# Flamingo two-layer block: gated cross-attention, quantised feed-forward and routed mixture of experts

A Trainium2 kernel in raw Bass, and a series of changes to it. Each change is traced through the code, then its result is given.

The kernel gives each engine one program in a block and orders the programs only with semaphores. TensorE forms products and transposes in the eight banks of `ps`; ScalarE takes the high part or the activation out of PSUM, and VectorE takes the low part, the layer norms, the routing and the residual additions into `xr`. The sync engine loads weights and stores the output, and GpSimd splits weights and scales the softmax. Attention runs over heads with the units of `STEP` sharing four banks, while banks 4 to 7 accumulate its output. The last stage runs a shared expert and then the routed experts, whose sum accumulates in banks 0 and 1 while banks 4 to 7 hold the `up` products in two pairs.

## The inputs

The reference program's inputs, by name, type and shape:

~~~text
x: float32 [4, 256, 256]
itok_BxS_13_99985: int32 [4, 256]
ctx_2048: float32 [4, 256, 256]
g_xattn: float32 [2]
g_ffn: float32 [2]
L0_ffn_w_gate: float32 [1024, 256]
L0_ffn_w_up: float32 [1024, 256]
L0_ffn_w_down: float32 [256, 1024]
L1_xattn_Wq: float32 [256, 2048]
L1_xattn_Wk: float32 [256, 2048]
L1_xattn_Wv: float32 [256, 2048]
L1_xattn_Wo: float32 [2048, 256]
L1_ffn_gate_w: float32 [32, 256]
L1_ffn_gate_bias: float32 [32]
L1_ffn_fc1_w: float32 [128, 256]
L1_ffn_fc2_w: float32 [256, 128]
L1_ffn_w1: float32 [32, 128, 128]
L1_ffn_w2: float32 [32, 128, 128]
L1_ffn_shared_up_w: float32 [512, 256]
L1_ffn_shared_down_w: float32 [256, 512]
~~~

## The kernel

This version passes the check below. Parts that the changes do not touch are left out, as marked.

~~~python
import concourse.bass as bass
from concourse import mybir
from contextlib import ExitStack
def flamingo_two_layer_kernel(nc, x, ids, ctx_t, g_xattn, g_ffn, w_gate_t, w_up_t, w_down_t,
                              w_qkv, w_o, gate_w_t, gate_bias, fc1_t, fc2_t, w1_t, w2_t,
                              shared_up_t, shared_down_t, consts, cw_scratch, out, batches):
    F32, F32R, BF16, I32 = mybir.dt.float32, mybir.dt.float32r, mybir.dt.bfloat16, mybir.dt.int32
    ALU, ACT, AX = mybir.AluOpType, mybir.ActivationFunctionType, mybir.AxisListType
    P = 128
    T, D = x.shape
    NB = batches
    S = T // NB
    NT = T // P
    DC = D // P
    NG = 2
    GN = NT // NG
    GT = T // NG
    INTER = w_gate_t.shape[1]
    IC = INTER // P
    NH = w_qkv.shape[0]
    E = gate_w_t.shape[1]
    NGRP, TOPG, TOPK = 4, 2, 8
    EG = E // NGRP
    SI = shared_up_t.shape[1]
    SC = SI // P
    LN_EPS, Q_EPS = 1e-5, 1e-5
    ROUTED_SCALE = 2.5
    TOK_PER_EXPERT = 12500 // NB
    ROUND = 12582912.0
    RSQRT_GUESS = float(0x5F3759DF - 2**31)
    QK_SCALE = float(P) ** -0.5
    W_COUNT = float(INTER * D)
    ctx = ExitStack()
    with ctx:
        def sb(name, shape, dt=F32, where=None):
            return (where or ctx).enter_context(nc.sbuf_tensor(name, shape, dt))
        def sem(name):
            return ctx.enter_context(nc.semaphore(name))
        xr = sb("xr", [P, NT, D])
        h = sb("h", [P, NT, D])
        hT_hi = sb("hT_hi", [P, DC, T], F32R)
        hT_lo = sb("hT_lo", [P, DC, T], F32R)
        cT_hi = sb("cT_hi", [P, DC, NB * S], F32R)
        cT_lo = sb("cT_lo", [P, DC, NB * S], F32R)
        cst = sb("cst", [P, 2, P])
        ident, had = cst[:, 0, :], cst[:, 1, :]
        ones = sb("ones", [P, P])
        zeros = sb("zeros", [P, 512], F32R)
        gl = sb("gl", [P, 4])
        tg = sb("tg", [P, 4])
        st = sb("st", [P, NT, 6])
        mv = sb("mv", [P, NT, 2])
# ... lines 53 to 160 left out
        ps = ctx.enter_context(nc.psum_tensor("ps", [P, 8, 512], F32))
# ... lines 162 to 192 left out
        y2_cleared, y2_part, y2_filled, y2_taken = sem("y2_cleared"), sem("y2_part"), sem("y2_filled"), sem("y2_taken")
        su_hi_done, su_split = sem("su_hi_done"), sem("su_split")
        logit_filled, sc_done = sem("logit_filled"), sem("sc_done")
        xl_filled, xl_hi_done, xl_done = sem("xl_filled"), sem("xl_hi_done"), sem("xl_done")
        su_filled, su_relu, su_taken = sem("su_filled"), sem("su_relu"), sem("su_taken")
        y3_filled, y3_taken = sem("y3_filled"), sem("y3_taken")
        cw_ready, cwT_filled, cwT_done = sem("cw_ready"), sem("cwT_filled"), sem("cwT_done")
        w1_split = sem("w1_split")
        up_filled, relu_done, wa_done, e_z_done, down_done = (
            sem("up_filled"), sem("relu_done"), sem("wa_done"), sem("e_z_done"), sem("down_done"))
        yl_done, y4_filled, y4_taken = sem("yl_done"), sem("y4_filled"), sem("y4_taken")
        block = ctx.enter_context(nc.Block())
        STEP = ["S0", "Q0", "S1", "Q1", "S2", "K0", "S3", "T0",
                "K1", "T1", "V0", "T2", "V1", "T3", "O0", "O1"]
        FIRST = ["K0", "K1", "V0", "V1", "Q0", "Q1"]
        LAST = [u for u in STEP if u[0] not in "QKV"]
        SPLIT = [u for u in STEP if u[0] != "S"]
        SPLIT_LAST = [u for u in LAST if u[0] != "S"]
        BANK = {u: p % 4 for p, u in enumerate(STEP)}
        FIRST_BANK = {u: p % 4 for p, u in enumerate(FIRST)}
        def filled(i, u, units=STEP):
            return len(FIRST) + len(STEP) * i + units.index(u) + 1
        def split(i, u, units=SPLIT):
            return len(FIRST) + len(SPLIT) * i + units.index(u) + 1
        Y3_BANK = [0, 1, 3, 4]
        @block.sync
        def _(sp):
            sp.dma_start(xr[:, 0:GN, :], x[0:GT, :].rearrange("(n p) d -> p n d", p=P)).then_inc(ld_x[0], 16)
            sp.dma_start(cst[:, :, :], consts).then_inc(ld_const, 16)
            sp.dma_start(cT_raw[:, :, :], ctx_t.rearrange("(c p) n -> p c n", p=P)).then_inc(ld_ctx, 16)
            sp.dma_start(xr[:, GN:NT, :], x[GT:T, :].rearrange("(n p) d -> p n d", p=P)).then_inc(ld_x[1], 16)
            sp.dma_start(ids_row[:, :], ids.rearrange("(a t) -> a t", a=1).broadcast_to([P, T])).then_inc(ld_ids, 16)
            sp.dma_start(ids_col[:, :], ids.rearrange("(n p) -> p n", p=P),
                         allow_slow_non_contiguous=True).then_inc(ld_ids, 16)
            sp.dma_start(gl[:, 0:2], g_xattn.rearrange("(a t) -> a t", a=1).broadcast_to([P, 2])).then_inc(ld_gates, 16)
            sp.dma_start(gl[:, 2:4], g_ffn.rearrange("(a t) -> a t", a=1).broadcast_to([P, 2])).then_inc(ld_gates, 16)
            for i, (w, c) in enumerate(((w_gate_t, DC), (w_up_t, DC), (w_down_t, IC))):
                sp.dma_start(wraw[i][:, :].rearrange("p (c n) -> p c n", c=c),
                             w.rearrange("(c p) n -> p c n", p=P)).then_inc(ld_w[i], 16)
            for i in range(2):
                sp.dma_start(wqkv_raw[i][:, :, :, :], w_qkv[i]).then_inc(ld_qkv[i], 16)
                sp.dma_start(wo_raw[i][:, :], w_o[i]).then_inc(ld_wo[i], 16)
            sp.dma_start(fc1_raw[:, :, :], fc1_t.rearrange("(c p) n -> p c n", p=P)).then_inc(ld_small, 16)
            sp.dma_start(gw_raw[:, :, :], gate_w_t.rearrange("(c p) n -> p c n", p=P)).then_inc(ld_small, 16)
            sp.dma_start(fc2[:, :], fc2_t).then_inc(ld_small, 16)
            sp.dma_start(gbias[:, :], gate_bias.rearrange("(a t) -> a t", a=1).broadcast_to([P, E])).then_inc(ld_small, 16)
            with sp.Fori(0, NH // 2 - 1) as i:
                for b in range(2):
                    sp.wait_ge(qkv_split, i * 2 + b + 1)
                    sp.dma_start(wqkv_raw[b][:, :, :, :], w_qkv[i * 2 + (b + 2)]).then_inc(ld_qkv[b], 16)
                    sp.wait_ge(wo_split, i * 2 + b + 1)
                    sp.dma_start(wo_raw[b][:, :], w_o[i * 2 + (b + 2)]).then_inc(ld_wo[b], 16)
            sp.wait_ge(y2_filled, 4)
            sp.dma_start(su_raw[:, :, :], shared_up_t.rearrange("(c p) n -> p c n", p=P)).then_inc(ld_shared, 16)
            sp.dma_start(sd[:, :, :], shared_down_t.rearrange("(c p) n -> p c n", p=P)).then_inc(ld_shared, 16)
            for i in range(2):
                sp.dma_start(w1_raw[i][:, :, :], w1_t[2 * i:2 * i + 2].rearrange("e p n -> p e n")).then_inc(ld_w1[i], 16)
                sp.dma_start(w2[i][:, :, :], w2_t[2 * i:2 * i + 2].rearrange("e p n -> p e n")).then_inc(ld_w2[i], 16)
            sp.wait_ge(cwT_done, 1)
            for n in range(NT):
                sp.dma_start(cw_scratch[:, n * P:(n + 1) * P],
                             cwT[(n % GN) * E:(n % GN + 1) * E, (n // GN) * P:(n // GN + 1) * P]).then_inc(cw_stored, 16)
            sp.wait_ge(cw_stored, 16 * NT)
            for j in range(4):
                sp.dma_start(cw_row[j][:, :], cw_scratch[j:j + 1, :].broadcast_to([P, T])).then_inc(ld_cw[j], 16)
            with sp.Fori(0, E // 4 - 1) as i:
                for j in range(4):
                    sp.wait_ge(wa_done, i * 4 + j + 1)
                    sp.dma_start(cw_row[j][:, :], cw_scratch[bass.ds(i * 4 + (j + 4), 1), :].broadcast_to([P, T])).then_inc(ld_cw[j], 16)
                    if j % 2:
                        b = j // 2
                        sp.wait_ge(w1_split, i * 2 + b + 1)
                        sp.dma_start(w1_raw[b][:, :, :], w1_t[bass.ds(i * 4 + (2 * b + 4), 2)].rearrange("e p n -> p e n")).then_inc(ld_w1[b], 16)
                        sp.wait_ge(down_done, i * 4 + j + 1)
                        sp.dma_start(w2[b][:, :, :], w2_t[bass.ds(i * 4 + (2 * b + 4), 2)].rearrange("e p n -> p e n")).then_inc(ld_w2[b], 16)
            for g in range(NG):
                sp.wait_ge(y4_taken, GN * (g + 1))
                sp.dma_start(out[g * GT:(g + 1) * GT, :].rearrange("(n p) d -> p n d", p=P),
                             xr[:, g * GN:(g + 1) * GN, :]).then_inc(out_stored, 16)
            sp.wait_ge(out_stored, 16 * NG)
        @block.gpsimd
        def _(pool):
            steps = [0]
            def own(ins):
                steps[0] += 1
                ins.then_inc(pool_step, 1)
                pool.wait_ge(pool_step, steps[0])
            nc.gpsimd.memset(ones[:, :], 1.0).then_inc(set_up, 1)
            nc.gpsimd.memset(zeros[:, :].bitcast(F32), 0.0).then_inc(set_up, 1)
            def high(dst, src):
                return nc.gpsimd.tensor_tensor(dst, src, zeros[:, 0:1].bitcast(F32).to_broadcast([P, src.shape[1]]), ALU.add)
# ... lines 284 to 314 left out
            def clip_q2(g):
                for j in range(GN):
                    n = g * GN + j
                    pool.wait_ge(q2_done, n + 1)
                    nc.gpsimd.tensor_scalar(q2[:, j % 2, :], q2[:, j % 2, :], ROUND + 127.0, ROUND - 128.0,
                                            ALU.min, ALU.max).then_inc(q2_clipped, 1)
            fly_diffs(0)
            clip_q2(0)
            fly_diffs(1)
            clip_q2(1)
            def attend(i):
                for b in range(NB):
                    pool.wait_ge(rsum_done, i * NB + b + 1)
                    nc.gpsimd.tensor_tensor(probs[:, b, :, :], probs[:, b, :, :],
                                            rsum[:, b, :].unsqueeze(2).to_broadcast([P, 2, S]), ALU.mult).then_inc(probs_done, 1)
# ... lines 330 to 361 left out
            def split_w1(b, landed, count):
                pool.wait_ge(ld_w1[b], landed)
                high(w1_hi[b][:, :, :].rearrange("p e n -> p (e n)"), w1_raw[b][:, :, :].rearrange("p e n -> p (e n)")).then_inc(pool_step, 1)
                pool.wait_ge(pool_step, count)
                nc.gpsimd.tensor_tensor(w1_lo[b][:, :, :], w1_raw[b][:, :, :], w1_hi[b][:, :, :].bitcast(F32),
                                        ALU.subtract).then_inc(w1_split, 1)
# ... lines 368 to 375 left out
        def _(act):
            act.wait_ge(ld_gates, 32)
            nc.scalar.activation(tg[:, :], gl[:, :], ACT.Tanh).then_inc(tanh_done, 1)
            def norm_hi(k, g, bank):
                act.wait_ge(hT_filled, k * NG + g + 1)
                nc.scalar.activation(hT_hi[:, :, g * GT:(g + 1) * GT], ps[:, bank:bank + 2, :], ACT.Copy).then_inc(hT_hi_done, 1)
            act.wait_ge(ld_ctx, 16)
            nc.scalar.activation(cT_hi[:, :, :], cT_raw[:, :, :], ACT.Copy).then_inc(ctx_hi_done, 1)
            for g in range(NG):
                norm_hi(0, g, 0)
            for g in range(NG):
                act.wait_ge(a_filled, NB * g + 1)
                nc.scalar.activation(a_sel[:, g, :, :], ps[:, 2:4, :], ACT.Copy).then_inc(a_first_copied, 1)
                act.wait_ge(a_taken, (NB - 1) * (g + 1))
                nc.scalar.activation(a_silu[:, :, :], a_sel[:, g, :, :], ACT.Silu).then_inc(a_silu_done, 1)
                act.wait_ge(z_ready, g + 1)
                nc.scalar.activation(z_hi[:, g, :, :], a_sel[:, g, :, :], ACT.Copy).then_inc(z_hi_done, 1)
            def gate_silus(g):
                act.wait_ge(sB_filled, g + 1)
                act.wait_ge(wscale_done, 1)
                nc.scalar.activation(sB[:, :], ps[:, 4, :], ACT.Copy, scale=wmean[:, 0:1]).then_inc(sB_done, 1)
                for c in range(IC):
                    act.wait_ge(gs_done, IC * g + c + 1)
                    if IC * g + c >= 2:
                        act.wait_ge(gu_taken, IC * g + c - 1)
                    nc.scalar.activation(gate_silu[:, c % 2, :], gate_s[:, c % 2, :], ACT.Silu).then_inc(silu_done, 1)
            def quant_steps(g):
                for j in range(GN + 1):
                    if j < GN:
                        n = g * GN + j
                        act.wait_ge(s2_ready, n + 1)
                        if n >= 2:
                            act.wait_ge(q2T_filled, n - 1)
                        b = 6 * (j % 2)
                        nc.scalar.activation(q2[:, j % 2, :], ps[:, b:b + 2, :], ACT.Copy,
                                             scale=am2[:, j % 2, 2:3], bias=ROUND).then_inc(q2_done, 1)
                    if j:
                        n = g * GN + j - 1
                        act.wait_ge(q2T_filled, n + 1)
                        if n >= 2:
                            act.wait_ge(y1_filled, n - 1)
                        b = 2 + 2 * ((j - 1) % 2)
                        nc.scalar.activation(q2T[:, (j - 1) % 2, :, :], ps[:, b:b + 2, :], ACT.Copy, bias=-ROUND).then_inc(q2T_done, 1)
            gate_silus(0)
            gate_silus(1)
# ... lines 421 to 424 left out
            def unit_dst(kind, half, par):
                if kind == "Q":
                    return qT_hi[par][:, half * GT:(half + 1) * GT], QK_SCALE
                if kind == "K":
                    return kT_hi[par][:, half * GT:(half + 1) * GT], 1.0
                if kind == "V":
                    return v_hi[par][:, half * GN:(half + 1) * GN, :], 1.0
                if kind == "T":
                    return pT_hi[:, half, :, :], 1.0
                return oT_hi[:, half * GT:(half + 1) * GT], 1.0
            def high_part(u, bank, par, at):
                act.wait_ge(unit_filled, at)
                dst, scale = unit_dst(u[0], int(u[1]), par)
                nc.scalar.activation(dst, ps[:, bank, :], ACT.Copy, scale=scale).then_inc(hi_done, 1)
            def attend(i, par, units=STEP):
                for u in units:
                    if u[0] == "S":
                        b = int(u[1])
                        act.wait_ge(max_done, i * NB + b + 1)
                        for t in range(2):
                            last = nc.scalar.activation(probs[:, b, t, :], ps[:, BANK[u], t * S:(t + 1) * S], ACT.Exp,
                                                        bias=nmax[:, b, t:t + 1], accum_out=esum[:, b, t:t + 1])
                        last.then_inc(exp_done, 1)
                    else:
                        p = 1 - par if u[0] in "QKV" else par
                        high_part(u, BANK[u], p, filled(i, u, units))
            for n, u in enumerate(FIRST):
                high_part(u, FIRST_BANK[u], 0, n + 1)
            with act.Fori(0, NH // 2 - 1) as i:
                for par in range(2):
                    attend(i * 2 + par, par)
            attend(NH - 2, 0)
            attend(NH - 1, 1, LAST)
            for g in range(NG):
                norm_hi(2, g, 0)
                act.wait_ge(logit_filled, g + 1)
                nc.scalar.activation(sc[:, g * GN:(g + 1) * GN, :],
                                     ps[:, 2, g * GN * E:(g + 1) * GN * E].rearrange("p (n e) -> p n e", e=E),
                                     ACT.Sigmoid).then_inc(sc_done, 1)
                act.wait_ge(xl_filled, g + 1)
                nc.scalar.activation(xl_hi[:, g * GT:(g + 1) * GT], ps[:, 3, :], ACT.Copy).then_inc(xl_hi_done, 1)
            for n in range(NG * SC):
                act.wait_ge(su_filled, n + 1)
                nc.scalar.activation(s_relu[:, n % 2, :], ps[:, 4 + n % SC, :], ACT.Relu).then_inc(su_relu, 1)
                act.wait_ge(su_relu, n + 1)
                nc.scalar.activation(s_act[:, n % SC, n // SC * GT:(n // SC + 1) * GT], s_relu[:, n % 2, :], ACT.Square)\
                    .then_inc(su_taken, 1)
            act.wait_ge(cwT_filled, 1)
            nc.scalar.activation(cwT[:, :], ps[:, 2, 0:NG * P], ACT.Copy).then_inc(cwT_done, 1)
            def expert(e, j, first):
                act.wait_ge(up_filled, e + (j + 1))
                if not (first and j < 2):
                    act.wait_ge(e_z_done, e + (j - 1))
                nc.scalar.activation(e_relu[j % 2][:, :], ps[:, 4 + 2 * (j % 2):6 + 2 * (j % 2), :], ACT.Relu).then_inc(relu_done, 1)
            for j in range(4):
                expert(0, j, True)
            with act.Fori(1, E // 4) as i:
                for j in range(4):
                    expert(i * 4, j, False)
            act.wait_ge(down_done, E)
            nc.scalar.activation(yl[:, :], ps[:, 0:2, :], ACT.Copy).then_inc(yl_done, 1)
        @block.vector
        def _(dve):
            steps = [0]
            V = nc.vector
            def own(ins):
                steps[0] += 1
                ins.then_inc(dve_step, 1)
                dve.wait_ge(dve_step, steps[0])
            def norm(g):
                t0, t1 = g * GN, (g + 1) * GN
                for n in range(t0, t1):
                    last = V.bn_stats(st[:, n, :], xr[:, n, :])
                own(last)
                for n in range(t0, t1):
                    last = V.bn_aggr(mv[:, n, :], st[:, n, :])
                own(last)
                v, y, t = ln_v[:, t0:t1], ln_y[:, t0:t1], ln_t[:, t0:t1]
                own(V.tensor_scalar(v, mv[:, t0:t1, 1], LN_EPS, None, ALU.add))
                own(V.tensor_scalar(ln_i[:, t0:t1], v.bitcast(I32), 1, None, ALU.logical_shift_right))
                own(V.tensor_scalar(y.bitcast(I32), ln_i[:, t0:t1], -1.0, RSQRT_GUESS, ALU.mult, ALU.add))
                for _ in range(3):
                    own(V.scalar_tensor_tensor(t, y, 0.5, y, ALU.mult, ALU.mult))
                    own(V.tensor_tensor(t, t, v, ALU.mult))
                    own(V.scalar_tensor_tensor(y, t, 1.5, y, ALU.subtract, ALU.mult))
                for n in range(t0, t1):
                    last = V.tensor_scalar(h[:, n, :], xr[:, n, :], mv[:, n, 0:1], ln_y[:, n:n + 1], ALU.subtract, ALU.mult)
                return last
            def norm_lo(k, g, bank):
                dve.wait_ge(hT_hi_done, k * NG + g + 1)
                s = slice(g * GT, (g + 1) * GT)
                V.tensor_tensor(hT_lo[:, :, s], ps[:, bank:bank + 2, :], hT_hi[:, :, s].bitcast(F32), ALU.subtract).then_inc(hT_done, 1)
            for g in range(NG):
                dve.wait_ge(ld_x[g], 16)
# ... lines 519 to 523 left out
            for e in range(1, NB):
                V.tensor_scalar(ge_row[:, e - 1, :], ids_row[:, :], float(e * TOK_PER_EXPERT), None, ALU.is_ge)
                last = V.tensor_scalar(ge_col[:, e - 1, :], ids_col[:, :], float(e * TOK_PER_EXPERT), None, ALU.is_ge)
            own(last)
            norm_lo(0, 1, 0)
# ... lines 529 to 532 left out
            dve.wait_ge(tanh_done, 1)
            own(V.tensor_scalar(tgm[:, :, :], tgm[:, :, :], tg[:, 0:1], None, ALU.mult))
            for g in range(NG):
                s = slice(g * GT, (g + 1) * GT)
                for e in range(1, NB):
                    dve.wait_ge(a_filled, NB * g + e + 1)
# ... lines 539 to 554 left out
            def add_experts(g):
                for n in range(g * GN, (g + 1) * GN):
                    dve.wait_ge(y0_filled, n + 1)
                    for e in range(NB):
                        b = (6 if n % 2 == 0 else 0) + e // 2
                        ins = V.scalar_tensor_tensor(xr[:, n, :], ps[:, b, (e % 2) * D:(e % 2 + 1) * D], tgm[:, e, n:n + 1],
                                                     xr[:, n, :], ALU.mult, ALU.add)
                        if e < NB - 1:
                            own(ins)
                    ins.then_inc(y0_taken, 1)
                dve.wait_ge(y0_taken, (g + 1) * GN)
            def quantise(g):
# ... lines 567 to 576 left out
                own(last)
                V.tensor_scalar(qtok[:, :, :], qtok[:, :, :], ROUND + 127.0, ROUND - 128.0, ALU.min, ALU.max).then_inc(q1_ready, 1)
                own(V.tensor_scalar(am_c[:, s], am[:, s], 1.0 / 128.0, None, ALU.mult))
                if g:
# ... lines 581 to 653 left out
            def low_part(u, bank, par, at):
                dve.wait_ge(hi_done, at)
                kind, half = u[0], int(u[1])
                s, n = slice(half * GT, (half + 1) * GT), slice(half * GN, (half + 1) * GN)
                src = ps[:, bank, :]
                if kind == "Q":
                    ins = V.scalar_tensor_tensor(qT_lo[par][:, s], src, QK_SCALE, qT_hi[par][:, s].bitcast(F32),
                                                 ALU.mult, ALU.subtract)
                elif kind == "K":
                    ins = V.tensor_tensor(kT_lo[par][:, s], src, kT_hi[par][:, s].bitcast(F32), ALU.subtract)
                elif kind == "V":
                    ins = V.tensor_tensor(v_lo[par][:, n, :].rearrange("p n d -> p (n d)"), src,
                                          v_hi[par][:, n, :].rearrange("p n d -> p (n d)").bitcast(F32), ALU.subtract)
                elif kind == "T":
                    ins = V.tensor_tensor(pT_lo[:, half, :, :].rearrange("p c q -> p (c q)"), src,
                                          pT_hi[:, half, :, :].rearrange("p c q -> p (c q)").bitcast(F32), ALU.subtract)
                else:
                    ins = V.tensor_tensor(oT_lo[:, s], src, oT_hi[:, s].bitcast(F32), ALU.subtract)
                ins.then_inc(lo_done, 1)
            def attend(i, par, units=STEP, splits=SPLIT):
                for p, u in enumerate(units):
                    if u[0] == "S":
                        b = int(u[1])
                        dve.wait_ge(unit_filled, filled(i, u, units))
                        V.tensor_reduce(nmax[:, b, :], ps[:, BANK[u], :].rearrange("p (t k) -> p t k", t=2), AX.X, ALU.max,
                                        negate=True).then_inc(max_done, 1)
                        if b:
                            inverse_sum(i, b - 1)
                    else:
                        low_part(u, BANK[u], 1 - par if u[0] in "QKV" else par, split(i, u, splits))
                    if u == "T0":
                        inverse_sum(i, NB - 1)
            def inverse_sum(i, b):
                dve.wait_ge(exp_done, i * NB + b + 1)
                V.reciprocal(rsum[:, b, :], esum[:, b, :]).then_inc(rsum_done, 1)
            for n, u in enumerate(FIRST):
                low_part(u, FIRST_BANK[u], 0, n + 1)
            with dve.Fori(0, NH // 2 - 1) as i:
                for par in range(2):
                    attend(i * 2 + par, par)
            attend(NH - 2, 0)
            attend(NH - 1, 1, LAST, SPLIT_LAST)
            for g in range(NG):
                for n in range(g * GN, (g + 1) * GN):
                    dve.wait_ge(y2_filled, n // 2 + 1)
                    last = V.scalar_tensor_tensor(xr[:, n, :], ps[:, 4 + n // 2, (n % 2) * D:(n % 2 + 1) * D], tg[:, 1:2],
                                                  xr[:, n, :], ALU.mult, ALU.add).then_inc(y2_taken, 1)
                dve.wait_ge(y2_taken, (g + 1) * GN)
                norm(g).then_inc(h_ready, 1)
            for g in range(NG):
                norm_lo(2, g, 0)
                dve.wait_ge(xl_hi_done, g + 1)
                V.tensor_tensor(xl_lo[:, g * GT:(g + 1) * GT], ps[:, 3, :], xl_hi[:, g * GT:(g + 1) * GT].bitcast(F32),
                                ALU.subtract).then_inc(xl_done, 1)
            dve.wait_ge(sc_done, NG)
            dve.wait_ge(ld_small, 64)
            own(V.tensor_tensor(sbias[:, :, :], sc[:, :, :],
                                gbias[:, :].unsqueeze(1).to_broadcast([P, NT, E]), ALU.add))
            for n in range(NT):
                for q in range(NGRP):
                    last = V.max(gtop[:, n * NGRP + q, :], sbias[:, n, q * EG:(q + 1) * EG])
            own(last)
            own(V.tensor_tensor(gscore[:, :, :].rearrange("p n q -> p (n q)"), gtop[:, :, 0], gtop[:, :, 1], ALU.add))
# ... lines 717 to 725 left out
            V.memset(masked[:, :, :], -3.0e38)
            own(V.tensor_scalar(gmask[:, :, :], grank[:, :, :], float(TOPG), None, ALU.is_lt))
            own(V.tensor_copy(gmask8[:, :, :].rearrange("p n (q k) -> p (n q) k", k=EG),
                              gmask[:, :, :].rearrange("p n q -> p (n q)").unsqueeze(2).to_broadcast([P, NT * NGRP, EG])))
            own(V.copy_predicated(masked[:, :, :], gmask8[:, :, :], sbias[:, :, :]))
            for n in range(NT):
                last = V.max(top8[:, n, :], masked[:, n, :])
            own(last)
            for n in range(NT):
                last = V.match_replace(left[:, n, :], top8[:, n, :], masked[:, n, :], -3.4e38)
            own(last)
            own(V.tensor_tensor(sel[:, :, :], masked[:, :, :], left[:, :, :], ALU.not_equal))
            own(V.tensor_tensor(wsel[:, :, :], sel[:, :, :], sc[:, :, :], ALU.mult))
            own(V.tensor_reduce(wden[:, :], wsel[:, :, :], AX.X, ALU.add))
            own(V.reciprocal(wden[:, :], wden[:, :]))
            own(V.tensor_scalar(wden[:, :], wden[:, :], ROUTED_SCALE, None, ALU.mult))
            V.tensor_tensor(cw[:, :, :], wsel[:, :, :], wden[:, :].unsqueeze(2).to_broadcast([P, NT, E]), ALU.mult)\
                .then_inc(cw_ready, 1)
            for n in range(NT):
                dve.wait_ge(y3_filled, n // 2 + 1)
                V.scalar_tensor_tensor(xr[:, n, :], ps[:, Y3_BANK[n // 2], (n % 2) * D:(n % 2 + 1) * D], tg[:, 3:4], xr[:, n, :],
                                       ALU.mult, ALU.add).then_inc(y3_taken, 1)
            def expert(e, j, landed, first):
                up = ps[:, 4 + 2 * (j % 2):6 + 2 * (j % 2), :].rearrange("p b t -> p (b t)")
                dve.wait_ge(relu_done, e + (j + 1))
                dve.wait_ge(ld_cw[j], landed)
                V.scalar_tensor_tensor(e_wa[j % 2][:, :], up, 0.0, cw_row[j][:, :], ALU.max, ALU.mult).then_inc(wa_done, 1)
                dve.wait_ge(wa_done, e + (j + 1))
                if not (first and j < 2):
                    dve.wait_ge(down_done, e + (j - 1))
                V.tensor_tensor(e_z[j % 2][:, :], e_wa[j % 2][:, :], e_relu[j % 2][:, :], ALU.mult).then_inc(e_z_done, 1)
            for j in range(4):
                expert(0, j, 16, True)
            with dve.Fori(1, E // 4) as i:
                for j in range(4):
                    expert(i * 4, j, i * 16 + 16, False)
            dve.wait_ge(y3_taken, NT)
            for n in range(NT):
                dve.wait_ge(y4_filled, n // 2 + 1)
                V.scalar_tensor_tensor(xr[:, n, :], ps[:, 4 + n // 2, (n % 2) * D:(n % 2 + 1) * D], tg[:, 3:4], xr[:, n, :],
                                       ALU.mult, ALU.add).then_inc(y4_taken, 1)
        @block.tensor
        def _(pe):
            mm = nc.tensor.matmul
            def product(dst, lhs, rhs, first=True, last=True, check=True):
                (l_hi, l_lo), (r_hi, r_lo) = lhs, rhs
                kw = {} if check else {"skip_group_check": True}
                mm(dst, l_lo, r_hi, start=first, stop=False, **kw)
                mm(dst, l_hi, r_lo, start=False, stop=False, **kw)
                return mm(dst, l_hi, r_hi, start=False, stop=last, **kw)
            def both(hi, lo, *at):
                return hi[at], lo[at]
            A = slice(None)
            def transpose_norm(k, g, bank):
                pe.wait_ge(h_ready, k * NG + g + 1)
                for c in range(DC):
                    for j in range(GN):
                        last = nc.tensor.transpose(ps[:, bank + c, j * P:(j + 1) * P], h[:, g * GN + j, c * P:(c + 1) * P], ident)
                last.then_inc(hT_filled, 1)
            pe.wait_ge(ld_const, 16)
# ... lines 786 to 805 left out
            for g in range(NG):
# ... lines 807 to 816 left out
                if g == 0:
                    pe.wait_ge(set_up, 2)
                    pe.wait_ge(wsum_done, 1)
                    pe.wait_ge(a_taken, (NB - 1) * NG)
                    mm(ps[:, 2, 0:3], ones[:, :], wsum[:, :], start=True, stop=True).then_inc(wtot_filled, 1)
            w_gate = wq8[0][:, :].rearrange("p (c n) -> p c n", c=DC)
            w_up = wq8[1][:, :].rearrange("p (c n) -> p c n", c=DC)
# ... lines 824 to 847 left out
            def hadamard(n):
                if n >= 2:
                    pe.wait_ge(y1_taken, n - 1)
                b, j = 6 * (n % 2), n % GN
                for c in range(IC):
                    last = mm(ps[:, b + c // 4, (c % 4) * P:(c % 4 + 1) * P], inner_b[:, c, j * P:(j + 1) * P], had,
                              start=True, stop=True)
                last.then_inc(had_filled, 1)
# ... lines 856 to 887 left out
            def unit(u, bank, par):
# ... lines 889 to 917 left out
                last.then_inc(unit_filled, 1)
            def attend(i, par, units=STEP, splits=SPLIT):
                pe.wait_ge(lo_done, i * len(SPLIT) + len(FIRST))
                for p, u in enumerate(units):
                    before_u = [v for v in units[:p] if BANK[v] == BANK[u]]
# ... lines 923 to 935 left out
                for n in range(NT):
                    if n % GN == 0:
                        pe.wait_ge(lo_done, split(i, "O" + str(n // GN), splits))
                    last = product(ps[:, 4 + n // 2, (n % 2) * D:(n % 2 + 1) * D],
                                   both(oT_hi, oT_lo, A, slice(n * P, (n + 1) * P)), (wo_hi[par][:, :], wo_lo[par][:, :]),
                                   False, final and n % 2 == 1, check=False)
                    if final and n % 2:
                        last.then_inc(y2_filled, 1)
            pe.wait_ge(y1_taken, NT)
            pe.wait_ge(q2T_done, NT)
            for b in range(4):
                mm(ps[:, 4 + b, :], zeros[:, 0:P], zeros[:, :], start=True, stop=False, skip_group_check=True)
            pe.wait_ge(qkv_split, 1)
            for n, u in enumerate(FIRST):
# ... lines 950 to 953 left out
                unit(u, FIRST_BANK[u], 0)
            with pe.Fori(0, NH // 2 - 1) as i:
                for par in range(2):
                    attend(i * 2 + par, par)
            attend(NH - 2, 0)
            attend(NH - 1, 1, LAST, SPLIT_LAST)
            pe.wait_ge(lo_done, len(FIRST) + len(SPLIT) * (NH - 1) + len(SPLIT_LAST))
            pe.wait_ge(small_split, 1)
            for g in range(NG):
                s = slice(g * GT, (g + 1) * GT)
                if g:
                    pe.wait_ge(hT_done, 2 * NG + g)
# ... lines 966 to 969 left out
                        last = product(ps[:, 2, n * E:(n + 1) * E], both(hT_hi, hT_lo, A, c, slice(n * P, (n + 1) * P)),
                                       both(gw_hi, gw_lo, A, c, A), c == 0, c == DC - 1)
                last.then_inc(logit_filled, 1)
                if g:
                    pe.wait_ge(xl_done, g)
                for c in range(DC):
                    last = product(ps[:, 3, :], both(fc1_hi, fc1_lo, A, c, A), both(hT_hi, hT_lo, A, c, s), c == 0, c == DC - 1)
                last.then_inc(xl_filled, 1)
            pe.wait_ge(su_split, 1)
            pe.wait_ge(y2_taken, NT)
            for n in range(NG * SC):
                g, m = n // SC, n % SC
                if g:
                    pe.wait_ge(su_taken, n - SC + 1)
                for c in range(DC):
                    last = product(ps[:, 4 + m, :], both(su_hi, su_lo, A, c, slice(m * P, (m + 1) * P)),
                                   both(hT_hi, hT_lo, A, c, slice(g * GT, (g + 1) * GT)), c == 0, c == DC - 1)
                last.then_inc(su_filled, 1)
            pe.wait_ge(xl_done, NG)
            for n in range(NT):
                if n % GN == 0:
                    pe.wait_ge(su_taken, SC * (n // GN + 1))
                if n == 6:
                    pe.wait_ge(su_taken, SC * NG)
                for c in range(SC):
                    last = mm(ps[:, Y3_BANK[n // 2], (n % 2) * D:(n % 2 + 1) * D], s_act[:, c, n * P:(n + 1) * P], sd[:, c, :],
                              start=(c == 0), stop=(c == SC - 1))
                if n % 2:
                    last.then_inc(y3_filled, 1)
            pe.wait_ge(cw_ready, 1)
            pe.wait_ge(sc_done, NG)
            for q in range(NG):
                last = nc.tensor.transpose(ps[:, 2, q * P:(q + 1) * P],
                                           cw[:, q * GN:(q + 1) * GN, :].rearrange("p n e -> p (n e)"), ident)
            last.then_inc(cwT_filled, 1)
            def up(e, j, split_count, free):
                pe.wait_ge(w1_split, split_count)
                if free:
                    pe.wait_ge(wa_done, e + (j - 1))
                    pe.wait_ge(relu_done, e + (j - 1))
                w = both(w1_hi[j // 2 % 2], w1_lo[j // 2 % 2], A, j % 2, A)
                for t in range(2):
                    last = product(ps[:, 4 + 2 * (j % 2) + t, :], w, both(xl_hi, xl_lo, A, slice(t * 512, (t + 1) * 512)))
                last.then_inc(up_filled, 1)
            def experts(e, i, final):
                for j in range(4):
                    if not (final and j >= 2):
                        up(e, j + 2, i * 2 + ((j + 2) // 2 + 1), True)
                    pe.wait_ge(e_z_done, e + (j + 1))
                    pe.wait_ge(ld_w2[j // 2], i * 16 + 16)
                    for t in range(2):
                        last = mm(ps[:, t, :], w2[j // 2][:, j % 2, :], e_z[j % 2][:, t * 512:(t + 1) * 512],
                                  start=False, stop=final and j == 3, skip_group_check=True)
                    last.then_inc(down_done, 1)
            pe.wait_ge(y3_taken, NT)
            for b in range(2):
                mm(ps[:, b, :], zeros[:, 0:P], zeros[:, :], start=True, stop=False, skip_group_check=True)
            up(0, 0, 1, False)
            up(0, 1, 1, False)
            with pe.Fori(0, E // 4 - 1) as i:
                experts(i * 4, i, False)
            experts(E - 4, E // 4 - 1, True)
            pe.wait_ge(yl_done, 1)
            for n in range(NT):
                last = mm(ps[:, 4 + n // 2, (n % 2) * D:(n % 2 + 1) * D], yl[:, n * P:(n + 1) * P], fc2[:, :], start=True, stop=True)
                if n % 2:
                    last.then_inc(y4_filled, 1)
def kernel(**inputs):
    import numpy as np
    import concourse.bacc as bacc
    from concourse.bass_utils import run_bass_kernel_spmd
    a = {k: np.asarray(v) for k, v in inputs.items()}
    B, S, D = a["x"].shape
    T, P = B * S, 128
    heads = a["L1_xattn_Wq"].shape[1] // P
    def head_columns(w):
        return w.reshape(D // P, P, heads, P).transpose(2, 1, 0, 3)
# ... lines 1047 to 1073 left out
    args = [nc.dram_tensor(k, v.shape, mybir.dt.from_np(v.dtype), kind="ExternalInput").ap() for k, v in arrays.items()]
    experts = a["L1_ffn_gate_w"].shape[0]
    scratch = nc.dram_tensor("cw_scratch", (experts, T), mybir.dt.float32, kind="Internal").ap()
    out = nc.dram_tensor("out", (T, D), mybir.dt.float32, kind="ExternalOutput").ap()
# ... lines 1078 to 1081 left out
~~~

## The check

Each version is built for the chip and then run in the instruction-level simulator with its race detector on. The run must end, and the outputs must be finite and agree with the reference within bounds. A version can fail by a data race (a PSUM bank conflict among them), a semaphore race, a deadlock, NaN or inf, wrong values, a read of memory that it has not written, or a refusal by the build. The simulator fills memory that was never written with NaN and refuses most reads of bytes that still belong to an earlier tile.

## Change 1, to the kernel above

~~~diff
--- before.py
+++ after.py
@@ -27,7 +27,7 @@
     ROUTED_SCALE = 2.5
     TOK_PER_EXPERT = 12500 // NB
     ROUND = 12582912.0
-    RSQRT_GUESS = float(0x5F3759DF - 2**31)
+    RSQRT_GUESS = float(0x5F3759DF)
     QK_SCALE = float(P) ** -0.5
     W_COUNT = float(INTER * D)
     ctx = ExitStack()
~~~

The change sets the constant `RSQRT_GUESS` to `0x5F3759DF` without subtracting `2**31`, and leaves the three refinement passes in `norm` as they are. Two things are to be checked: whether `ln_y` has a positive sign after the third `ALU.subtract, ALU.mult` pass, and whether the integer written through `y.bitcast(I32)` is the bit pattern of a start from which those passes converge.

In `norm`, VectorE sets `t` to 0.5·y², multiplies it by `v`, and writes `y` with `ALU.subtract, ALU.mult`, which is (t − 1.5)·y. That is the Newton value y·(1.5 − 0.5·v·y²) with its sign turned, so each pass flips `y`. `for _ in range(3)` makes three flips. For v = 1 the start is now, up to fp32 rounding in the low bits, 0x5F3759DF − 0x1FC00000 = 0x3F7759DF: the sign bit is clear and y is about +0.966. After three flips `ln_y` is negative. The removed `- 2**31` set that sign bit.

The magnitude is unaffected: 0.966 lies within 4% of 1 and the passes converge from there, so `ln_y` ends at −1/sqrt(v).

`h` is (`xr` − mean)·`ln_y`, so every normalised row is negated. The sign does not cancel. The product of `hT_hi` and `gw_hi` goes through `ACT.Sigmoid`, and the `su_hi` product goes through `ACT.Relu` and `ACT.Square`; a negated argument changes both. The router scores and the shared-expert output are wrong, and `xr` carries wrong values to `out`.

Verdict: it gives wrong values.

Result: the version gave wrong values.

~~~text
output 0 (4, 256, 256): relative error 1.414e+00 (under 2e-2 is asked for); farthest at (0, 62, 62): 411.57757568359375 for -214.29627990722656
~~~

## Change 2, to the kernel above

~~~diff
--- before.py
+++ after.py
@@ -979,12 +979,20 @@
             pe.wait_ge(y2_taken, NT)
             for n in range(NG * SC):
                 g, m = n // SC, n % SC
+                if n == SC:
+                    pe.wait_ge(cw_ready, 1)
+                    pe.wait_ge(sc_done, NG)
+                    for q in range(NG):
+                        last = nc.tensor.transpose(ps[:, 2, q * P:(q + 1) * P],
+                                                   cw[:, q * GN:(q + 1) * GN, :].rearrange("p n e -> p (n e)"), ident)
+                    last.then_inc(cwT_filled, 1)
                 if g:
                     pe.wait_ge(su_taken, n - SC + 1)
                 for c in range(DC):
                     last = product(ps[:, 4 + m, :], both(su_hi, su_lo, A, c, slice(m * P, (m + 1) * P)),
                                    both(hT_hi, hT_lo, A, c, slice(g * GT, (g + 1) * GT)), c == 0, c == DC - 1)
                 last.then_inc(su_filled, 1)
+            pe.wait_ge(cwT_done, 1)
             pe.wait_ge(xl_done, NG)
             for n in range(NT):
                 if n % GN == 0:
~~~

The change adds the two `cw` transposes into bank 2 at `n == SC` of the `su_filled` loop, with a `cwT_done` wait after it, and keeps the later transposes. Two things are to be checked: whether ScalarE can reach `cwT_done` without anything TensorE issues after that wait, and whether the second write of bank 2 is ordered after every read of the first.

ScalarE reaches `cwT_done` after its NG * SC passes, each needing `su_filled` n + 1, then `act.wait_ge(cwT_filled, 1)`. TensorE issues all those products and the first two transposes ahead of `pe.wait_ge(cwT_done, 1)`. At n == SC it waits for `cw_ready`, which VectorE raises before its `y3_filled` loop, and for `sc_done` 2, which ScalarE raises before its `su_filled` loop. The `su_taken` waits name products already filled. Everything ScalarE needs stands before the wait, so the wait ends.

Bank 2 is first rewritten after `sc_done` 2, when both Sigmoid reads are over. The last transpose carries `cwT_filled`, and the Trainium skill's TensorE page says matmuls complete in program order, so the Copy sees both halves. Completion of that Copy raises `cwT_done`.

TensorE passes its wait on that count before the `y3_filled` products, and the kept transposes stand behind those. `Y3_BANK` = [0, 1, 3, 4] leaves bank 2 alone meanwhile. The second pair raises `cwT_filled` to 2 after the wait for 1 has passed; experts use banks 0, 1 and 4 to 7.

Verdict: it passes the check.

Result: the version passed the check.

## Change 3, on top of change 2

~~~diff
--- before.py
+++ after.py
@@ -27,7 +27,7 @@
     ROUTED_SCALE = 2.5
     TOK_PER_EXPERT = 12500 // NB
     ROUND = 12582912.0
-    RSQRT_GUESS = float(0x5F3759DF - 2**31)
+    RSQRT_GUESS = float(0x5F3759DF)
     QK_SCALE = float(P) ** -0.5
     W_COUNT = float(INTER * D)
     ctx = ExitStack()
@@ -463,14 +463,13 @@
                                      ACT.Sigmoid).then_inc(sc_done, 1)
                 act.wait_ge(xl_filled, g + 1)
                 nc.scalar.activation(xl_hi[:, g * GT:(g + 1) * GT], ps[:, 3, :], ACT.Copy).then_inc(xl_hi_done, 1)
+            act.wait_ge(cwT_filled, 1)
+            nc.scalar.activation(cwT[:, :], ps[:, 2, 0:NG * P], ACT.Copy).then_inc(cwT_done, 1)
             for n in range(NG * SC):
                 act.wait_ge(su_filled, n + 1)
+                if n >= 2:
+                    act.wait_ge(su_taken, n - 1)
                 nc.scalar.activation(s_relu[:, n % 2, :], ps[:, 4 + n % SC, :], ACT.Relu).then_inc(su_relu, 1)
-                act.wait_ge(su_relu, n + 1)
-                nc.scalar.activation(s_act[:, n % SC, n // SC * GT:(n // SC + 1) * GT], s_relu[:, n % 2, :], ACT.Square)\
-                    .then_inc(su_taken, 1)
-            act.wait_ge(cwT_filled, 1)
-            nc.scalar.activation(cwT[:, :], ps[:, 2, 0:NG * P], ACT.Copy).then_inc(cwT_done, 1)
             def expert(e, j, first):
                 act.wait_ge(up_filled, e + (j + 1))
                 if not (first and j < 2):
@@ -503,7 +502,7 @@
                 own(V.tensor_scalar(v, mv[:, t0:t1, 1], LN_EPS, None, ALU.add))
                 own(V.tensor_scalar(ln_i[:, t0:t1], v.bitcast(I32), 1, None, ALU.logical_shift_right))
                 own(V.tensor_scalar(y.bitcast(I32), ln_i[:, t0:t1], -1.0, RSQRT_GUESS, ALU.mult, ALU.add))
-                for _ in range(3):
+                for _ in range(4):
                     own(V.scalar_tensor_tensor(t, y, 0.5, y, ALU.mult, ALU.mult))
                     own(V.tensor_tensor(t, t, v, ALU.mult))
                     own(V.scalar_tensor_tensor(y, t, 1.5, y, ALU.subtract, ALU.mult))
@@ -681,7 +680,7 @@
                             inverse_sum(i, b - 1)
                     else:
                         low_part(u, BANK[u], 1 - par if u[0] in "QKV" else par, split(i, u, splits))
-                    if u == "T0":
+                    if p + 1 < len(units) and units[p + 1] == "T0":
                         inverse_sum(i, NB - 1)
             def inverse_sum(i, b):
                 dve.wait_ge(exp_done, i * NB + b + 1)
@@ -741,9 +740,14 @@
             own(V.tensor_scalar(wden[:, :], wden[:, :], ROUTED_SCALE, None, ALU.mult))
             V.tensor_tensor(cw[:, :, :], wsel[:, :, :], wden[:, :].unsqueeze(2).to_broadcast([P, NT, E]), ALU.mult)\
                 .then_inc(cw_ready, 1)
+            for n in range(NG * SC):
+                g, c = n // SC, n % SC
+                dve.wait_ge(su_relu, n + 1)
+                V.scalar_tensor_tensor(s_act[:, c, g * GT:(g + 1) * GT], ps[:, 4 + c, :], 0.0, s_relu[:, n % 2, :],
+                                       ALU.max, ALU.mult).then_inc(su_taken, 1)
             for n in range(NT):
                 dve.wait_ge(y3_filled, n // 2 + 1)
-                V.scalar_tensor_tensor(xr[:, n, :], ps[:, Y3_BANK[n // 2], (n % 2) * D:(n % 2 + 1) * D], tg[:, 3:4], xr[:, n, :],
+                V.scalar_tensor_tensor(xr[:, n, :], ps[:, n // 2, (n % 2) * D:(n % 2 + 1) * D], tg[:, 3:4], xr[:, n, :],
                                        ALU.mult, ALU.add).then_inc(y3_taken, 1)
             def expert(e, j, landed, first):
                 up = ps[:, 4 + 2 * (j % 2):6 + 2 * (j % 2), :].rearrange("p b t -> p (b t)")
@@ -997,19 +1001,11 @@
             for n in range(NT):
                 if n % GN == 0:
                     pe.wait_ge(su_taken, SC * (n // GN + 1))
-                if n == 6:
-                    pe.wait_ge(su_taken, SC * NG)
                 for c in range(SC):
-                    last = mm(ps[:, Y3_BANK[n // 2], (n % 2) * D:(n % 2 + 1) * D], s_act[:, c, n * P:(n + 1) * P], sd[:, c, :],
+                    last = mm(ps[:, n // 2, (n % 2) * D:(n % 2 + 1) * D], s_act[:, c, n * P:(n + 1) * P], sd[:, c, :],
                               start=(c == 0), stop=(c == SC - 1))
                 if n % 2:
                     last.then_inc(y3_filled, 1)
-            pe.wait_ge(cw_ready, 1)
-            pe.wait_ge(sc_done, NG)
-            for q in range(NG):
-                last = nc.tensor.transpose(ps[:, 2, q * P:(q + 1) * P],
-                                           cw[:, q * GN:(q + 1) * GN, :].rearrange("p n e -> p (n e)"), ident)
-            last.then_inc(cwT_filled, 1)
             def up(e, j, split_count, free):
                 pe.wait_ge(w1_split, split_count)
                 if free:
@@ -1019,24 +1015,24 @@
                 for t in range(2):
                     last = product(ps[:, 4 + 2 * (j % 2) + t, :], w, both(xl_hi, xl_lo, A, slice(t * 512, (t + 1) * 512)))
                 last.then_inc(up_filled, 1)
-            def experts(e, i, final):
+            def experts(e, i, first, final):
                 for j in range(4):
-                    if not (final and j >= 2):
-                        up(e, j + 2, i * 2 + ((j + 2) // 2 + 1), True)
+                    if not (final and j == 3):
+                        up(e, j + 1, i * 2 + ((j + 1) // 2 + 1), not (first and j == 0))
                     pe.wait_ge(e_z_done, e + (j + 1))
                     pe.wait_ge(ld_w2[j // 2], i * 16 + 16)
                     for t in range(2):
                         last = mm(ps[:, t, :], w2[j // 2][:, j % 2, :], e_z[j % 2][:, t * 512:(t + 1) * 512],
                                   start=False, stop=final and j == 3, skip_group_check=True)
                     last.then_inc(down_done, 1)
-            pe.wait_ge(y3_taken, NT)
+            pe.wait_ge(y3_taken, GN)
             for b in range(2):
                 mm(ps[:, b, :], zeros[:, 0:P], zeros[:, :], start=True, stop=False, skip_group_check=True)
             up(0, 0, 1, False)
-            up(0, 1, 1, False)
-            with pe.Fori(0, E // 4 - 1) as i:
-                experts(i * 4, i, False)
-            experts(E - 4, E // 4 - 1, True)
+            experts(0, 0, True, False)
+            with pe.Fori(1, E // 4 - 1) as i:
+                experts(i * 4, i, False, False)
+            experts(E - 4, E // 4 - 1, False, True)
             pe.wait_ge(yl_done, 1)
             for n in range(NT):
                 last = mm(ps[:, 4 + n // 2, (n % 2) * D:(n % 2 + 1) * D], yl[:, n * P:(n + 1) * P], fc2[:, :], start=True, stop=True)
~~~

The change moves the shared-expert squaring to VectorE, copies `cwT` earlier, uses banks `n // 2`, shortens the `up` lookahead, and alters the rsqrt start, its pass count and one `inverse_sum` position. Two things are to be checked: whether the waits on `cwT_filled`, `su_filled`, `su_relu` and `su_taken` form no cycle, and whether banks 0 to 7 are each rewritten only after their last reader.

TensorE fills the first SC products with no wait inside the loop. At n == SC it waits for `cw_ready` and `sc_done`, both raised before the other engines' `su` loops, and transposes ahead of its `su_taken` wait. ScalarE, held at `cwT_filled` 1, then copies and starts its Relus. Relu n needs `su_filled` n + 1 and, from n = 2, `su_taken` n − 1; VectorE's product n needs `su_relu` n + 1. Each wait names work already issued, so there is no cycle, and VectorE alone counts `su_taken`.

In banks 4 to 7, product n follows VectorE's read of product n − SC, itself after ScalarE's. `up(0, 0, 1, False)` and the unguarded `up` of expert 1 follow the wait for 2·SC; every later `up(e, j + 1, ...)` waits for `wa_done` and `relu_done` e + j, covering expert e + j − 1, its pair's previous user. Banks 0, 1 and 3 stand behind `xl_done` 2, bank 2 behind `cwT_done`. Accumulation retakes 0 and 1 after `y3_taken` 4, their four reads.

Four sign flips from a positive start leave `ln_y` positive. `inverse_sum(i, NB - 1)` needs only the Exp that the preceding `max_done` releases.

Verdict: it passes the check.

Result: the version passed the check.
